# Graph layer with edge aggregation, token mixing, routing and routed expert feed-forward

A Trainium2 kernel in raw Bass, and a series of changes to it. Each change is traced through the code, then its result is given.

The kernel aggregates messages over edges, runs a mixing branch, normalises and routes the nodes, and then walks MT expert tiles of SLOTS slots each. In the expert loop SP loads the raw weights of tile i, ScalarE copies them into a high F32R part, VectorE subtracts to get a low part, and PE sums the three products in TERMS. GPSIMD gathers rows of `xh_dram` by `slot_i` into three `xe` slots and scatters the weighted results from `yb` into `sum_dram` with an accumulating DMA; padding slots address zeroed rows from TRASH on. Counted semaphores order all engines, and `sum_dram` is copied to `out` once `s_add` shows every scatter landed.

## The inputs

The reference program's inputs, by name, type and shape:

~~~text
x: float32 [6250, 256]
src: int32 [100000]
dst: int32 [100000]
edge_weight: float32 [100000]
L0_gnn_weight1: float32 [64, 256]
L0_gnn_weight2: float32 [64, 256]
L0_gnn_gamma: float32 [256]
L0_gnn_beta: float32 [256]
L0_mix_w_qkv: float32 [256, 768]
L0_mix_b_qkv: float32 [768]
L0_mix_kln_g: float32 [32]
L0_mix_kln_b: float32 [32]
L0_mix_vln_g: float32 [32]
L0_mix_vln_b: float32 [32]
L0_mix_w1: float32 [256, 256]
L0_mix_b1: float32 [256]
L0_mix_w2: float32 [256, 256]
L0_mix_b2: float32 [256]
L0_ffn_Wr: float32 [256, 8]
L0_ffn_br: float32 [8]
L0_ffn_ln_g: float32 [8, 256]
L0_ffn_ln_b: float32 [8, 256]
L0_ffn_W1: float32 [8, 256, 1024]
L0_ffn_b1: float32 [8, 1024]
L0_ffn_W2: float32 [8, 1024, 256]
L0_ffn_b2: float32 [8, 256]
~~~

## The kernel

This version passes the check below. Parts that the changes do not touch are left out, as marked.

~~~python
from contextlib import ExitStack
import concourse.bass as bass
from concourse import mybir
P = 128
ALU = mybir.AluOpType
ACT = mybir.ActivationFunctionType
F32 = mybir.dt.float32
F32R = mybir.dt.float32r
BF16 = mybir.dt.bfloat16
I32 = mybir.dt.int32
U32 = mybir.dt.uint32
AX = mybir.AxisListType
EPS = 1e-5
N_ACC = 4
QUAD = 4
MIX_FIRST = 10
MIX_KV = 1.8
MIX_DENSE = 1.05
EARLY = 12
S_QUADS = 3
SLOTS = 256
class Steps:
    def __init__(self, e, sem):
        self.e, self.sem, self.n = e, sem, 0
    def done(self, instruction):
        instruction.then_inc(self.sem, 1)
        self.n += 1
    def wait(self):
        self.e.wait_ge(self.sem, self.n)
def gps_layer(nc, x, src, dst, ew, w_gnn1, w_gnn2, w_qkv, row_bkv, kv_ln, w_mix1, w_mix2, cols_mix,
              row_b2, w_router, row_br, w_up, w_down, cols_expert, row_be, out):
    N, D = x.shape
    E = src.shape[0]
    NX, _, H = w_up.shape
    NT = -(-N // P)
    NP_ = NT * P
    TAIL = N - (NT - 1) * P
    ET = -(-E // P)
    EG = -(-ET // P)
    E_TAIL = E - (ET - 1) * P
    KC = D // P
    HC = H // P
    HD = D // 8
    CH = 512
    NCH = -(-NP_ // CH)
    TRASH = NP_
    ACC_ROWS = NP_ + P
    MT = (NP_ * 2 + NX * (SLOTS - 1)) // SLOTS
    LISTS = MT * SLOTS // P
    DX = D + 4
    CT = 7
    G = NT // CT
    NQ = -(-ET // QUAD)
    Q4 = D // 4
    assert ACC_ROWS * D // P // 512 % 5 == 0
    assert ET % 2 == 0 and NT % CT == 0 and D == 2 * P and TRASH % 64 == 0 and LISTS <= P
    xn_dram = nc.dram_tensor("xn_dram", (NP_, D), F32, kind="Internal").ap()
    acc_dram = [nc.dram_tensor(f"acc{i}_dram", (ACC_ROWS, D), F32, kind="Internal").ap() for i in range(N_ACC)]
    xh_dram = nc.dram_tensor("xh_dram", (TRASH + 2 * P, DX), F32, kind="Internal").ap()
    sum_dram = nc.dram_tensor("sum_dram", (TRASH + 2 * P, D), F32, kind="Internal").ap()
    with ExitStack() as ctx:
        late = ctx.enter_context(ExitStack())
        def sem(name):
            return ctx.enter_context(nc.semaphore("s_" + name))
        def region(name, words, stack=ctx):
            t = stack.enter_context(nc.sbuf_tensor(name, [P, words], F32))
            at = [0]
            def carve(*shape, dtype=F32):
                n = 1
                for s in shape:
                    n *= s
                ap = t[:, at[0]:at[0] + n]
                at[0] += n
                assert at[0] <= words, (name, at[0], words)
# ... lines 75 to 81 left out
            def again():
                at[0] = 0
            carve.again = again
            return carve
        bank = [ctx.enter_context(nc.psum_tensor(f"bank{i}", [P, 512], F32)) for i in range(8)]
# ... lines 87 to 100 left out
        ones = ctx.enter_context(nc.sbuf_tensor("ones", [P, P], F32))
        node = region("node", NT * D)
        X = node(NT, D)
# ... lines 104 to 124 left out
        S = third(S_QUADS * QUAD, P)
        OH = third(2 * QUAD, P)
        B = third(2 * QUAD, P)
        M = third(2 * QUAD, D)
# ... lines 129 to 144 left out
        KV = work(KC, P)
# ... lines 146 to 193 left out
        EDGES, WEIGHTS = 16 * 12, 16 * 7
        def x_landed(c):
            return 32 if c == G - 1 else 16
        def ring_waits(e):
            e.wait_ge(s_xnd[0], 16 * 4)
            e.wait_ge(s_xnd[1], 16 * 3)
            e.wait_ge(s_xnTp, NT)
            e.wait_ge(s_xplus, G)
        def tiles(q):
            return range(q * QUAD, min((q + 1) * QUAD, ET))
        def row_pair(t):
            return t // 2 + 1
# ... lines 206 to 208 left out
        KV_STEPS = 1 + 4 * NT + 2 + 1
# ... lines 210 to 222 left out
        def some(steps, n):
            for _ in range(n):
                next(steps, None)
        def chunk(c):
            lo, hi = c * CH, min((c + 1) * CH, NP_)
            return lo, hi, hi - lo
# ... lines 229 to 234 left out
        USES = 3 * KC + 4
        def mix_bank(n):
            return bank[5 + n % 3]
        quat = [[(0, 1), (1, 1), (2, 1), (3, 1)], [(1, -1), (0, 1), (3, 1), (2, -1)],
                [(2, -1), (3, -1), (0, 1), (1, 1)], [(3, -1), (2, 1), (1, -1), (0, 1)]]
        def ham_block(i, a, b):
            return Hm[i][(a % 2) * Q4:(a % 2 + 1) * Q4, a // 2, b * Q4:(b + 1) * Q4]
        NEGATED = [(i, a, b) for i in range(2) for a in range(4) for b in range(4) if quat[a][b][1] < 0]
# ... lines 243 to 245 left out
        QE = QUAD * P
        q_full = E // QE
        def mix_tensor(e):
# ... lines 249 to 261 left out
            for t in range(NT):
# ... lines 263 to 266 left out
                if t == 0:
                    e.wait_ge(s_bias, 2)
                e.matmul(bank[5][:, :], ones_b, bkv_b, start=False, stop=True).then_inc(s_kvp, 1)
                yield
                yield
# ... lines 272 to 276 left out
            for g in range(2):
                e.wait_ge(s_svd, g + 1)
                if g == 0:
                    e.wait_ge(s_kvcp, NT)
                e.matmul(bank[5][:, g * P:(g + 1) * P], ones[:, :], kvd[:, 0:P], start=True, stop=True).then_inc(s_svp, 1)
                yield
            e.wait_ge(s_kvready, 1)
            for c in range(NCH):
# ... lines 285 to 295 left out
                for m in range(KC):
                    if n >= 3:
                        e.wait_ge(*mix_uses[n - 3])
                    e.wait_ge(s_mqa, KC * c + m + 1)
                    e.matmul(mix_bank(n)[:, 0:w], KV[:, m, :], qT[:, m, 0:w], start=True, stop=True).then_inc(s_mo, 1)
                    n += 1
                    yield
# ... lines 303 to 311 left out
                for j in range(w // P):
                    e.wait_ge(*mix_uses[n - 3])
                    e.wait_ge(s_mha, KC * c + KC)
                    for q in range(KC):
                        e.matmul(mix_bank(n)[:, 0:D], hT_mix[:, q, j * P:(j + 1) * P], Wm2[:, q, :], start=(q == 0), stop=False)
                    e.matmul(mix_bank(n)[:, 0:D], ones_b, b2_b, start=False, stop=True).then_inc(s_mfp, 1)
                    n += 1
                    if j % 2:
                        yield
        def tensor_edges(e):
# ... lines 322 to 329 left out
            e.wait_ge(s_diag, 2)
            e.matmul(bank[2][:, 0:2 * P], ones[:, :], diag.rearrange("p a b -> p (a b)"), start=True, stop=True).then_inc(s_diagp, 1)
            e.wait_ge(s_split, 1)
            for use in range(6):
# ... lines 334 to 341 left out
            e.wait_ge(s_miss, 1)
            e.matmul(bank[2][:, 0:1], ones[:, :], missed, start=True, stop=True).then_inc(s_missp, 1)
            def spread(q):
                if q >= 2:
# ... lines 346 to 387 left out
        def mix_vector(e):
            e.wait_ge(s_w, WEIGHTS)
            ring_waits(e)
            for row, row_b in ((bkv, bkv_b), (b2row, b2_b)):
# ... lines 392 to 402 left out
                vec.wait()
                e.scalar_tensor_tensor(out=row_b, in0=r, scalar=ident[:, 2:3], in1=row_b, op0=ALU.mult, op1=ALU.add).then_inc(s_bias, 1)
                e.wait_ge(s_bias, 1 if row is bkv else 2)
            yield
            d3 = kvd.rearrange("p (g d) -> p g d", d=HD)
# ... lines 408 to 439 left out
            for g in range(2):
                sums = kvar[:, 2 * g:2 * g + 2]
                R, T = kvs[:, g, 0:P], kvs[:, g, P:2 * P]
                vec.wait()
                vec.done(e.tensor_copy(sums, bank[6 + g][:, P:P + 2]))
                vec.wait()
                e.tensor_scalar(kvd[:, 0:P], ident, sums[:, 1:2], None, ALU.mult).then_inc(s_svd, 1)
                e.wait_ge(s_svp, g + 1)
                vec.done(e.tensor_tensor(heads4(R), heads4(bank[5][:, g * P:(g + 1) * P]), gv, ALU.mult))
# ... lines 449 to 487 left out
        def vector_edges(e):
            e.memset(ones[:, :], 1.0).then_inc(s_ones, 1)
            e.memset(zeros, 0.0).then_inc(s_zeros, 1)
            e.wait_ge(s_masks, 1)
            e.tensor_copy(ident_b, ident).then_inc(s_identb, 1)
            e.memset(ones_b, 1.0).then_inc(s_identb, 1)
            e.memset(eps_col, EPS).then_inc(s_identb, 1)
            e.memset(X[:, NT - 1, :], 0.0).then_inc(s_xpad, 1)
            for ap, v in ((raw_src, NP_ - 1), (raw_dst, N - 1), (raw_w, 0.0)):
                e.memset(ap[:, full, :], v).then_inc(s_epad, 1)
            e.memset(raw_dstq[:, 1, :], N - 1).then_inc(s_epad, 1)
            e.memset(bkv, 0.0).then_inc(s_wz, 1)
            e.memset(b2row, 0.0).then_inc(s_wz, 1)
            for c in range(G):
# ... lines 502 to 508 left out
                vec.wait()
                e.tensor_scalar(ve[:, a:b], mv[:, a:b, 1], EPS, None, ALU.add).then_inc(s_ve, 1)
                e.wait_ge(s_root, c + 1)
                e.reciprocal(rstd[:, a:b], ve[:, a:b]).then_inc(s_rstd, 1)
# ... lines 513 to 537 left out
            for h in range(2):
                e.tensor_scalar(diag[:, h, :], ident, least[:, h:h + 1], None, ALU.mult).then_inc(s_diag, 1)
            e.wait_ge(s_diagp, 1)
            e.tensor_copy(base_row, bank[2][:, 0:2 * P]).then_inc(s_base, 1)
# ... lines 542 to 563 left out
            def select(q):
# ... lines 565 to 569 left out
                e.tensor_tensor(S[:, at:at + n, :], bank[q % 2][:, 0:n * P].rearrange("p (a b) -> p a b", a=n),
                                src_c[:, lo:lo + n].unsqueeze(2).broadcast_to((P, n, P)), ALU.is_equal).then_inc(s_select, 1)
                if q >= 2:
                    e.wait_ge(s_bt, q - 1)
# ... lines 574 to 583 left out
            def indices(q):
                lo, hi = tiles(q)[0], tiles(q)[-1] + 1
                e.wait_ge(s_dup, q + 1)
                vec.done(e.scalar_tensor_tensor(out=dup[:, lo:hi], in0=dup[:, lo:hi], scalar=1.0, in1=trash_minus[:, lo:hi],
                                                op0=ALU.min, op1=ALU.mult))
                vec.wait()
                e.tensor_tensor(put_i[:, lo:hi], dup[:, lo:hi], src_c[:, lo:hi], ALU.add).then_inc(s_idx, 1)
# ... lines 591 to 647 left out
        def scalar_edges(e):
            e.wait_ge(s_epad, 3)
            for ap, dram in ((raw_src, src), (raw_dst, dst), (raw_w, ew)):
                e.dma_start(ap[:, 0:full, :], dram[0:e_full].rearrange("(g t j) -> t g j", t=P, j=P)).then_inc(s_edges, 16)
                e.dma_start(ap[0:last_rows, full, :],
                            dram[e_full:e_full + last_rows * P].rearrange("(t j) -> t j", j=P)).then_inc(s_edges, 16)
# ... lines 654 to 676 left out
            def between(q):
                n = len(tiles(q))
                e.wait_ge(s_bt, q + 1)
                if q >= 2:
                    e.wait_ge(s_sum, row_pair(tiles(q - 2)[-2]))
                e.activation(B[:, (q % 2) * QUAD:(q % 2) * QUAD + n, :].rearrange("p a b -> p (a b)"), bank[2][:, 0:n * P],
                             ACT.Copy).then_inc(s_Bs, 1)
# ... lines 684 to 701 left out
            for _ in mixer:
                pass
        def iota_mask(e, ap, op, step):
            return e.affine_select(out=ap, in_=ones[:, :], compare_op=op, fill=0.0, base=0,
                                   pattern=[[step, P]], channel_multiplier=-step)
        def gpsimd_edges(e):
            e.wait_ge(s_ones, 1)
            iota_mask(e, ident, ALU.is_equal, -1).then_inc(s_masks, 1)
            iota_mask(e, before, ALU.is_gt, 1).then_inc(s_masks, 1)
            iota_mask(e, after_, ALU.is_gt, -1).then_inc(s_masks, 1)
            e.iota(trash_col, [[0, 1]], base=TRASH, channel_multiplier=1,
                   allow_small_or_imprecise_dtypes=True).then_inc(s_masks, 1)
            e.iota(iota8, [[1, 8]], base=0, channel_multiplier=0, allow_small_or_imprecise_dtypes=True).then_inc(s_masks, 1)
            e.iota(iota_p, [[1, P]], base=0, channel_multiplier=0, allow_small_or_imprecise_dtypes=True).then_inc(s_masks, 1)
            for c in range(G):
                a, b = c * CT, (c + 1) * CT
                e.wait_ge(s_xn, b)
                e.tensor_tensor(X[:, a:b, :], X[:, a:b, :], xn_ring[:, c % 2], ALU.add).then_inc(s_xplus, 1)
            for q in range(NQ):
                e.wait_ge(s_idx, q + 1)
                for t in tiles(q):
# ... lines 723 to 728 left out
                    e.indirect_dma_start(acc_dram[i], bass.IndirectOffsetOnAxis(put_i[:, t:t + 1], 0), M[:, t % (2 * QUAD), :],
                                         None, compute_op=ALU.add).then_inc(s_put[i], 16)
        def sync_edges(e):
            xt = x[0:(NT - 1) * P, :].rearrange("(t p) d -> p t d", p=P)
# ... lines 733 to 737 left out
            PIECE = ACC_ROWS * D // P // 512 // 5
            def fill(n):
                i, j = n // 5, n % 5
                rows = acc_dram[i].rearrange("(p r) d -> p (r d)", p=P).rearrange("p (a b) -> p a b", b=512)
                e.dma_start(rows[:, j * PIECE:(j + 1) * PIECE, :],
                            zeros.unsqueeze(1).broadcast_to((P, PIECE, 512))).then_inc(s_acc0[i], 16)
            e.wait_ge(s_zeros, 1)
            for c in range(G):
# ... lines 746 to 752 left out
            def window(q):
                if q >= 3:
                    e.wait_ge(s_sum, row_pair(tiles(q - 3)[-2]))
                row = e.value_load(base_i[0:1, q:q + 1], min_val=0, max_val=NP_ - P)
                e.dma_start(win[:, q % 3, :], xn_dram[bass.ds(row, P), :]).then_inc(s_win[q % 3], 16)
            e.wait_ge(s_base, 2)
            ring_waits(e)
# ... lines 760 to 785 left out
        def if_missed(e):
            return e.If(e.value_load(missed_i[0:1, 0:1], min_val=0, max_val=E) != 0)
        def wait_added(e, t):
            e.wait_ge(added[t % N_ACC], 16 * (t // N_ACC + 1))
        with nc.Block() as block:
            @block.tensor
            def _(e):
                with if_missed(e):
                    def sum_missed(t):
# ... lines 795 to 798 left out
                        e.matmul(bank[3 + t % 2][:, 0:D], OH[:, t % 2, :], win[:, t % 3, :],
                                 start=True, stop=True).then_inc(second_sum, 1)
                    for t in range(ET):
                        if t >= 2:
# ... lines 803 to 811 left out
            def _(e):
                with if_missed(e):
                    e.tensor_scalar(far, dst_rel, float(P), None, ALU.is_ge).then_inc(second_table, 1)
                    e.wait_ge(second_table, 1)
                    e.scalar_tensor_tensor(out=far, in0=dst_rel, scalar=0.0, in1=far,
# ... lines 817 to 827 left out
                    for t in range(ET):
# ... lines 829 to 831 left out
                        e.tensor_scalar(OH[:, t % 2, :], bank[t % 2][:, 0:P], src_c[:, t:t + 1], missing[:, t:t + 1],
                                        ALU.is_equal, ALU.mult).then_inc(second_select, 1)
            @block.scalar
            def _(e):
# ... lines 836 to 843 left out
            def _(e):
                with if_missed(e):
                    def put_missed(t):
                        e.wait_ge(second_row, t + 1)
                        if t >= N_ACC:
                            wait_added(e, t - N_ACC)
                        e.indirect_dma_start(acc_dram[t % N_ACC], bass.IndirectOffsetOnAxis(put_i[:, t:t + 1], 0),
                                             M[:, QUAD + t % 2, :], None, compute_op=ALU.add).then_inc(added[t % N_ACC], 16)
                    e.wait_ge(second_table, 5)
                    for t in range(ET):
                        if t >= 3:
                            e.wait_ge(second_sum, t - 2)
                        e.indirect_dma_start(win[:, t % 3, :], None, xn_dram,
                                             bass.IndirectOffsetOnAxis(dst_ci[:, t:t + 1], 0)).then_inc(got[t % 3], 16)
                        if t:
                            put_missed(t - 1)
                    put_missed(ET - 1)
            @block.sync
            def _(e):
                with if_missed(e):
                    for t in range(ET - N_ACC, ET):
                        wait_added(e, t)
# ... lines 866 to 884 left out
        L = work(NT, NX)
# ... lines 886 to 907 left out
        endf = work(NX)
        base = work(NX)
        tile_start = work(MT)
        tcmp = work(MT, NX)
        hot_lo = work(4, 2 * P // 2).bitcast(BF16).rearrange("p s (i n) -> p s i n", i=2)
        hot = work(4, 2 * LISTS // 2).bitcast(BF16).rearrange("p s (i n) -> p s i n", i=2)
        hot_hi = work(4, 4 * LISTS // 2).bitcast(BF16).rearrange("p s (i v n) -> p s i v n", i=2, v=2)
        iota_b = work(P // 2).bitcast(BF16)
        slot_f = work(LISTS)
        slot_t = work(LISTS)
        slot_pad = work(LISTS // 2, 2)
        s_accl = [sem(f"accl{i}") for i in range(3)]
        s_accs, s_accp, s_newT, s_o1p, s_o1 = sem("accs"), sem("accp"), sem("newT"), sem("o1p"), sem("o1")
        s_bst, s_bnv, s_bnr, s_bn, s_tanh = sem("bst"), sem("bnv"), sem("bnr"), sem("bn"), sem("tanh")
        s_tok, s_brz, s_rw, s_xtra = sem("tok"), sem("brz"), sem("rw"), sem("xtra")
        s_o2p, s_x2, s_ve2, s_root2 = sem("o2p"), sem("xsum"), sem("ve2"), sem("root2")
        s_z, s_zp, s_zT, s_lg = sem("z"), sem("zp"), sem("zT"), sem("lg")
# ... lines 925 to 927 left out
        s_xhd = [sem(f"xhd{i}") for i in range(3)]
        s_flat, s_rank, s_tst, s_tex = sem("flat"), sem("rank"), sem("tst"), sem("tex")
        s_hot, s_hota, s_list = sem("hot"), sem("hota"), sem("list")
        s_slot = sem("slot")
        pairs = -(-NT // 2)
        def in_pair(u):
            return range(2 * u, min(2 * u + 2, NT))
        products = [[u // 2 - 1] if u % 2 == 0 and u else [] for u in range(pairs)]
        measures = [[u // 2 - 1] if u % 2 and u > 1 else [] for u in range(pairs)]
        def group(g):
            return range(g * CT, (g + 1) * CT)
# ... lines 939 to 941 left out
        def nth_root(norm, g):
            return roots.index((norm, g)) + 1
        def landed_rows(e):
            for i in range(3):
                e.wait_ge(s_xhd[i], 16 * len(range(i, G, 3)))
        def tensor_nodes(e):
# ... lines 948 to 979 left out
            def turn(t):
                e.wait_ge(s_z, t + 1)
                if t >= 3:
                    e.wait_ge(s_zT, t - 2)
                for q in range(KC):
                    k = e.transpose(bank[(3, 6, 7)[t % 3]][:, q * P:(q + 1) * P], xh[t // CT % 3][:, t % CT, q * P:(q + 1) * P], ident)
                k.then_inc(s_zp, 1)
            def logit(t):
# ... lines 988 to 992 left out
                for q in range(KC):
                    e.matmul(pl, zT[:, t % 2, q, :], Wr[:, q, :], start=(q == 0), stop=False)
                e.matmul(pl, ones[:, :], brow, start=False, stop=True).then_inc(s_lg, 1)
            for t in range(2 * CT):
                second_product(t)
# ... lines 998 to 1008 left out
            e.matmul(bank[0][:, 0:NT * NX], ones[:, :], flat, start=True, stop=True)
            e.matmul(bank[1][:, 0:NT * NX], before, flat, start=True, stop=True).then_inc(s_rank, 1)
            e.wait_ge(s_zT, NT)
            for t in range(NT):
# ... lines 1013 to 1019 left out
        def vector_nodes(e):
            def measure(c):
                lo, hi = c * CH, min((c + 1) * CH, N)
                for m in range(KC):
                    e.wait_ge(s_o1, KC * c + m + 1)
                    e.bn_stats(bst[:, m, c, :], out1T[:, m, lo:hi]).then_inc(s_bst, 1)
# ... lines 1026 to 1041 left out
            vec.wait()
            e.tensor_scalar(bsc, bmv[:, :, 1], EPS, None, ALU.add).then_inc(s_bnv, 1)
            e.wait_ge(s_bnr, 1)
            vec.done(e.reciprocal(bsc, bsc))
# ... lines 1046 to 1062 left out
            def second_sum(t):
                e.wait_ge(s_o2p, t + 1)
                e.tensor_tensor(X[:, t, :], X[:, t, :], bank[t % 3][:, 0:D], ALU.add).then_inc(s_x2, 1)
            def norm_variance(a, b):
                vec.wait()
                e.tensor_scalar(ve[:, a:b], mv[:, a:b, 1], EPS, None, ALU.add).then_inc(s_ve2, 1)
            def norm_inverse(norm, g):
                a, b = g * CT, (g + 1) * CT
                e.wait_ge(s_root2, nth_root(norm, g))
                vec.done(e.reciprocal(rstd[:, a:b], ve[:, a:b]))
                vec.wait()
            def first_norm(g):
                norm_inverse(1, g)
                if g >= 3:
                    e.wait_ge(s_xhd[g % 3], 16 * (g // 3))
                for t in group(g):
                    e.tensor_scalar(xh[g % 3][:, t - g * CT, 0:D], X[:, t, :], mv[:, t, 0:1], rstd[:, t:t + 1],
                                    ALU.subtract, ALU.mult).then_inc(s_z, 1)
# ... lines 1081 to 1172 left out
            vec.wait()
            e.wait_ge(s_tst, 1)
            vec.done(e.tensor_tensor(tcmp, tile_start.unsqueeze(2).broadcast_to((P, MT, NX)),
                                     endf.unsqueeze(1).broadcast_to((P, MT, NX)), ALU.is_ge))
# ... lines 1177 to 1180 left out
            vec.wait()
            e.tensor_copy(tex_i, tex).then_inc(s_tex, 1)
            vec.done(e.tensor_tensor(base, endf, tot, ALU.subtract))
            vec.done(e.tensor_tensor(place, place, cnt, ALU.subtract))
# ... lines 1185 to 1204 left out
            for t in range(NT):
                s = t % 4
                if t >= 4:
                    e.wait_ge(s_list, t - 3)
                e.tensor_tensor(hot[:, s], iota_b[:, 0:LISTS].unsqueeze(1).broadcast_to((P, 2, LISTS)),
                                pos_hi[:, t, :].unsqueeze(2).broadcast_to((P, 2, LISTS)), ALU.is_equal).then_inc(s_hot, 1)
                e.tensor_tensor(hot_lo[:, s], iota_b.unsqueeze(1).broadcast_to((P, 2, P)),
                                pos_lo[:, t, :].unsqueeze(2).broadcast_to((P, 2, P)), ALU.is_equal).then_inc(s_hot, 1)
            e.wait_ge(s_list, NT)
            vec.done(e.tensor_scalar(slot_f, bank[7][:, 0:LISTS], 64.0, float(TRASH), ALU.mult, ALU.add))
            vec.wait()
            vec.done(e.tensor_tensor(slot_f, slot_f, bank[7][:, LISTS:2 * LISTS], ALU.add))
            vec.wait()
            e.wait_ge(s_tst, 2)
            vec.done(e.scalar_tensor_tensor(out=slot_t, in0=slot_f, scalar=float(TRASH), in1=slot_pad.rearrange("p a b -> p (a b)"),
                                            op0=ALU.is_equal, op1=ALU.mult))
            vec.wait()
            e.tensor_tensor(slot_i, slot_f, slot_t, ALU.max).then_inc(s_slot, 1)
        def scalar_nodes(e):
            def first_evict(c):
                lo, hi, w = chunk(c)
                for m in range(KC):
                    e.wait_ge(s_o1p, KC * c + m + 1)
                    e.activation(out1T[:, m, lo:hi], bank[4 + (2 * c + m) % 4][:, 0:w], ACT.Copy).then_inc(s_o1, 1)
            evicted = 0
            for u in range(pairs):
                for t in in_pair(u):
                    e.wait_ge(s_accp, t + 1)
                    e.activation(newT[:, :, t * P:(t + 1) * P], bank[t % 4][:, 0:2 * P].rearrange("p (k n) -> p k n", k=KC),
                                 ACT.Copy).then_inc(s_newT, 1)
                for c in products[u]:
                    first_evict(c)
                    evicted += 1
            for c in range(evicted, NCH):
                first_evict(c)
            e.wait_ge(s_bnv, 1)
            e.activation(bsc, bsc, ACT.Sqrt).then_inc(s_bnr, 1)
            for half in range(2):
                rows = slice(TRASH + half * P, TRASH + (half + 1) * P)
                e.dma_start(xh_dram[rows, :], zeros[:, 0:DX]).then_inc(s_xtra, 16)
                e.dma_start(sum_dram[rows, :], zeros[:, 0:D]).then_inc(s_xtra, 16)
            e.wait_ge(s_bn, 1)
            for c in range(NCH):
                lo, hi, w = chunk(c)
                for m in range(KC):
                    k = e.activation(out1T[:, m, lo:hi], out1T[:, m, lo:hi], ACT.Tanh, bias=bbi[:, m:m + 1], scale=bsc[:, m:m + 1])
                k.then_inc(s_tanh, 1)
            def norm_root(norm, g):
                a, b = g * CT, (g + 1) * CT
                e.wait_ge(s_ve2, nth_root(norm, g))
                e.activation(ve[:, a:b], ve[:, a:b], ACT.Sqrt).then_inc(s_root2, 1)
            norm_root(1, 0)
            norm_root(1, 1)
            for g in range(G):
                a, b = g * CT, (g + 1) * CT
                for t in group(g):
                    e.wait_ge(s_zp, t + 1)
                    if t >= 2:
                        e.wait_ge(s_lg, t - 1)
                    e.activation(zT[:, t % 2], bank[(3, 6, 7)[t % 3]][:, 0:2 * P].rearrange("p (k n) -> p k n", k=KC),
                                 ACT.Copy).then_inc(s_zT, 1)
                norm_root(2, g)
                if g + 2 < G:
                    norm_root(1, g + 2)
                e.wait_ge(s_sm, 2 * g + 2)
                e.activation(L[:, a:b], L[:, a:b], ACT.Exp)
                e.activation(prob[:, a:b], prob[:, a:b], ACT.Exp).then_inc(s_exp, 1)
            for t in range(NT):
                s = t % 4
                e.wait_ge(s_hot, 2 * t + 1)
                if t >= 4:
                    e.wait_ge(s_list, t - 3)
                for v, part in enumerate((token_hi, token_lo)):
                    k = e.activation(hot_hi[:, s, :, v, :], hot[:, s], ACT.Copy, scale=part[:, t:t + 1])
                k.then_inc(s_hota, 1)
        def gpsimd_nodes(e):
            e.wait_ge(s_bn, 1)
            e.iota(token, [[P, NT]], base=0, channel_multiplier=1).then_inc(s_tok, 1)
            e.iota(tile_start, [[SLOTS, MT]], base=0, channel_multiplier=0,
                   allow_small_or_imprecise_dtypes=True).then_inc(s_tst, 1)
            e.iota(slot_pad, [[0, LISTS // 2], [P, 2]], base=TRASH, channel_multiplier=1,
                   allow_small_or_imprecise_dtypes=True).then_inc(s_tst, 1)
        def sync_nodes(e):
            e.wait_ge(s_mfin, NT)
            e.wait_ge(s_mh, KC * NCH)
            e.wait_ge(s_mfp, NT)
            e.wait_ge(s_mha, KC * NCH)
            e.wait_ge(s_ham, 1)
            for u in range(pairs):
                n = len(in_pair(u))
                if u >= 3:
                    e.wait_ge(s_accp, in_pair(u - 3)[-1] + 1)
                for i in range(N_ACC):
                    e.dma_start(accs[:, u % 3, i, 0:n * D].rearrange("p (t d) -> p t d", d=D),
                                acc_dram[i][2 * u * P:(2 * u + n) * P, :].rearrange("(t p) d -> p t d", p=P)).then_inc(s_accl[u % 3], 16)
            e.wait_ge(s_brz, 1)
            e.dma_start(brow[0:1, :], row_br.rearrange("(a n) -> a n", a=1)).then_inc(s_rw, 16)
            e.dma_start(Wr, w_router.rearrange("(k p) n -> p k n", p=P)).then_inc(s_rw, 16)
            def summed(g):
                e.wait_ge(s_x2, CT * (g + 1))
                e.dma_start(sum_dram[g * CT * P:(g + 1) * CT * P, :].rearrange("(t p) d -> p t d", p=P),
                            X[:, g * CT:(g + 1) * CT, :]).then_inc(s_sumd, 16)
            def normed(g):
                e.wait_ge(s_wgt, g + 1)
                e.wait_ge(s_xh, g + 1)
                e.wait_ge(s_idf, g + 1)
                e.dma_start(xh_dram[g * CT * P:(g + 1) * CT * P, :].rearrange("(t p) d -> p t d", p=P),
                            xh[g % 3]).then_inc(s_xhd[g % 3], 16)
            summed(0)
            summed(1)
            for g in range(G):
                if g + 2 < G:
                    summed(g + 2)
                if g:
                    normed(g - 1)
            normed(G - 1)
# ... lines 1321 to 1326 left out
        up = ctx.enter_context(nc.sbuf_tensor("up_parts", [P, 4 * KC * H + 2 * 2 * KC * SLOTS], F32R))
        down = ctx.enter_context(nc.sbuf_tensor("down_parts", [P, 4 * HC * D + 2 * HC * SLOTS], F32R))
        def parts(tensor, at, n, a, b):
            return tensor[:, at:at + n * a * b].rearrange("p (n a b) -> p n a b", n=n, a=a)
        W1s = parts(up, 0, 4, KC, H)
        xTs = parts(up, 4 * KC * H, 4, KC, SLOTS)
        W2s = parts(down, 0, 4, HC, D)
        hTs = parts(down, 4 * HC * D, 2, HC, SLOTS)
        node.again()
        xe = node(3, 2, DX)
        ecol = node(3, 2 * KC + HC)
        erow = node(3, D)
        xf = node(KC, SLOTS)
        hf = node(2, 2 * SLOTS)
        yb = node(2, 2, D)
        wsel = node(2, 4)
        s_w1 = [sem(f"w1{i}") for i in range(2)]
        s_w2 = [sem(f"w2{i}") for i in range(2)]
        s_ec = [sem(f"ec{i}") for i in range(3)]
        s_xe = [sem(f"xe{i}") for i in range(3)]
        s_w1h, s_w2h, s_w1l, s_w2l = sem("w1h"), sem("w2h"), sem("w1l"), sem("w2l")
        s_xeT, s_xf, s_xl, s_wr, s_ws = sem("xeT"), sem("xf"), sem("xl"), sem("wr"), sem("ws")
        s_l1, s_g, s_hh, s_hl, s_l2 = sem("l1"), sem("g"), sem("hh"), sem("hl"), sem("l2")
        s_y, s_add, s_out = sem("y"), sem("add"), sem("out")
        TERMS = ((0, 0), (0, 1), (1, 0))
        WIDE = 1024
        WIDES = KC * H // WIDE
        def flat_part(Ws, i, half, j):
            w = Ws[:, 2 * (i % 2) + half].rearrange("p a b -> p (a b)")
            return w[:, j * WIDE:(j + 1) * WIDE]
        def flat_raw(W, i, j):
            return W[:, i % 2].rearrange("p a b -> p (a b)")[:, j * WIDE:(j + 1) * WIDE]
        def tensor_experts(e):
            def rows_in(i):
                e.wait_ge(s_xe[i % 3], 32 * (i // 3 + 1))
                if i:
                    e.wait_ge(s_xf, i)
                for q in range(KC):
                    for c in range(2):
                        k = e.transpose(bank[0][:, q * SLOTS + c * P:q * SLOTS + (c + 1) * P], xe[:, i % 3, c, q * P:(q + 1) * P], ident)
                k.then_inc(s_xeT, 1)
            e.wait_ge(s_slot, 1)
            rows_in(0)
            for i in range(MT):
                b = i % 2
                e.wait_ge(s_xl, i + 1)
                e.wait_ge(s_w1l, WIDES * (i + 1))
                for h in range(HC):
                    if i and h % 2 == 0:
                        e.wait_ge(s_g, HC * (i - 1) + h + 2)
                    ps = bank[1 + (h // 2) % 4][:, (h % 2) * SLOTS:(h % 2 + 1) * SLOTS]
                    for q in range(KC):
                        for wp, xp in TERMS:
                            k = e.matmul(ps, W1s[:, 2 * b + wp, q, h * P:(h + 1) * P], xTs[:, 2 * b + xp, q, :],
                                         start=(q == 0 and (wp, xp) == TERMS[0]), stop=(q == KC - 1 and (wp, xp) == TERMS[-1]))
                    k.then_inc(s_l1, 1)
                if i + 1 < MT:
                    rows_in(i + 1)
                e.wait_ge(s_w2l, WIDES * (i + 1))
                if i:
                    e.wait_ge(s_y, 2 * i)
                for h in range(HC):
                    if h % 2 == 0:
                        e.wait_ge(s_hl, 4 * i + h // 2 + 1)
                    for c in range(2):
                        for hp, wp in TERMS:
                            k = e.matmul(bank[5 + c][:, 0:D], hTs[:, hp, h, c * P:(c + 1) * P], W2s[:, 2 * b + wp, h, :],
                                         start=(h == 0 and hp == 0 and wp == 0), stop=(h == HC - 1 and hp == 1))
                k.then_inc(s_l2, 1)
        def vector_experts(e):
            def low(i, W, Ws, high, done, j):
                e.wait_ge(high, WIDES * (i + 1))
                e.tensor_tensor(flat_part(Ws, i, 1, j), flat_raw(W, i, j), flat_part(Ws, i, 0, j).bitcast(F32),
                                ALU.subtract).then_inc(done, 1)
            def rows_in(i):
                b = i % 2
                e.wait_ge(s_xf, i + 1)
                if i >= 2:
                    e.wait_ge(s_l1, HC * (i - 1))
                vec.done(e.tensor_copy(xTs[:, 2 * b], xf))
                vec.wait()
                e.tensor_tensor(xTs[:, 2 * b + 1], xf, xTs[:, 2 * b].bitcast(F32), ALU.subtract).then_inc(s_xl, 1)
                ws = wsel[:, b, :].rearrange("p (c n) -> p c n", n=2)
                e.wait_ge(s_xe[i % 3], 32 * (i // 3 + 1))
                if i >= 2:
                    e.wait_ge(s_y, 2 * (i - 1))
                e.tensor_scalar(ws, xe[:, i % 3, :, D + 2:D + 4], tex[:, i:i + 1], None, ALU.is_equal).then_inc(s_wr, 1)
                e.wait_ge(s_wr, 2 * i + 1)
                e.tensor_tensor(ws, ws, xe[:, i % 3, :, D:D + 2], ALU.mult).then_inc(s_wr, 1)
                e.wait_ge(s_wr, 2 * i + 2)
                e.tensor_tensor(wsel[:, b, 0:4:2], wsel[:, b, 0:4:2], wsel[:, b, 1:4:2], ALU.add).then_inc(s_ws, 1)
            e.wait_ge(s_o2p, NT)
            e.wait_ge(s_slot, 1)
            landed_rows(e)
            e.wait_ge(s_exp, G)
            for j in range(WIDES):
                low(0, W1, W1s, s_w1h, s_w1l, j)
            rows_in(0)
            for j in range(WIDES):
                low(0, W2, W2s, s_w2h, s_w2l, j)
            for i in range(MT):
                b = i % 2
                for j in range(4):
                    two = hTs[:, :, 2 * j:2 * j + 2, :].rearrange("p n a b -> p n (a b)")
                    e.wait_ge(s_hh, 4 * i + j + 1)
                    if i:
                        e.wait_ge(s_l2, i)
                    e.tensor_tensor(two[:, 1], hf[:, j % 2, :], two[:, 0].bitcast(F32), ALU.subtract).then_inc(s_hl, 1)
                    if i + 1 < MT and j % 2:
                        low(i + 1, W1, W1s, s_w1h, s_w1l, j // 2)
                if i + 1 < MT:
                    rows_in(i + 1)
                    for j in range(WIDES):
                        low(i + 1, W2, W2s, s_w2h, s_w2l, j)
                for c in range(2):
                    e.wait_ge(s_l2, i + 1)
                    e.wait_ge(s_ec[i % 3], 32 * (i // 3 + 1))
                    if i >= 2 and c == 0:
                        e.wait_ge(s_add, 16 * 2 * (i - 1))
                    vec.done(e.tensor_tensor(yb[:, b, c, :], bank[5 + c][:, 0:D], erow[:, i % 3, :], ALU.add))
                    vec.wait()
                    e.wait_ge(s_ws, i + 1)
                    e.tensor_scalar(yb[:, b, c, :], yb[:, b, c, :], wsel[:, b, 2 * c:2 * c + 1], None, ALU.mult).then_inc(s_y, 1)
        def scalar_experts(e):
            def high(i, W, Ws, loaded, done):
                e.wait_ge(loaded[i % 2], 16 * (i // 2 + 1))
                for j in range(WIDES):
                    k = e.activation(flat_part(Ws, i, 0, j), flat_raw(W, i, j), ACT.Copy)
                    k.then_inc(done, 1)
            def rows_in(i):
                e.wait_ge(s_xeT, i + 1)
                e.wait_ge(s_ec[i % 3], 32 * (i // 3 + 1))
                if i:
                    e.wait_ge(s_xl, i)
                for q in range(KC):
                    k = e.activation(xf[:, q, :], bank[0][:, q * SLOTS:(q + 1) * SLOTS], ACT.Identity,
                                     bias=ecol[:, i % 3, KC + q:KC + q + 1], scale=ecol[:, i % 3, q:q + 1])
                k.then_inc(s_xf, 1)
            e.wait_ge(s_o2p, NT)
            high(0, W1, W1s, s_w1, s_w1h)
            rows_in(0)
            e.wait_ge(s_slot, 1)
            landed_rows(e)
            high(0, W2, W2s, s_w2, s_w2h)
            high(1, W1, W1s, s_w1, s_w1h)
            for i in range(MT):
                for j in range(4):
                    e.wait_ge(s_l1, HC * i + 2 * j + 2)
                    if 4 * i + j >= 2:
                        e.wait_ge(s_hl, 4 * i + j - 1)
                    for u in (2 * j, 2 * j + 1):
                        e.activation(hf[:, j % 2, (u % 2) * SLOTS:(u % 2 + 1) * SLOTS],
                                     bank[1 + j % 4][:, (u % 2) * SLOTS:(u % 2 + 1) * SLOTS], ACT.Gelu,
                                     bias=ecol[:, i % 3, 2 * KC + u:2 * KC + u + 1]).then_inc(s_g, 1)
                    e.wait_ge(s_g, HC * i + 2 * j + 2)
                    if i:
                        e.wait_ge(s_l2, i)
                    e.activation(hTs[:, 0, 2 * j:2 * j + 2, :].rearrange("p a b -> p (a b)"), hf[:, j % 2, :],
                                 ACT.Copy).then_inc(s_hh, 1)
                if i + 1 < MT:
                    rows_in(i + 1)
                    high(i + 1, W2, W2s, s_w2, s_w2h)
                if i + 2 < MT:
                    e.wait_ge(s_l1, HC * (i + 1))
                    high(i + 2, W1, W1s, s_w1, s_w1h)
        def gpsimd_experts(e):
            def gather(i):
                if i >= 3:
                    e.wait_ge(s_xeT, i - 2)
                    e.wait_ge(s_wr, 2 * (i - 2))
                for c in range(2):
                    e.indirect_dma_start(xe[:, i % 3, c, :], None, xh_dram,
                                         bass.IndirectOffsetOnAxis(slot_i[:, 2 * i + c:2 * i + c + 1], 0)).then_inc(s_xe[i % 3], 16)
            e.wait_ge(s_slot, 1)
            e.wait_ge(s_xtra, 64)
            landed_rows(e)
            e.wait_ge(s_sumd, 16 * G)
            e.wait_ge(s_z, NT)
            for i in range(3):
                gather(i)
            for i in range(MT):
                if 3 <= i + 2 < MT:
                    gather(i + 2)
                for c in range(2):
                    n = 2 * i + c
                    e.wait_ge(s_y, n + 1)
                    if i and c == 0:
                        e.wait_ge(s_add, 16 * 2 * i)
                    e.indirect_dma_start(sum_dram, bass.IndirectOffsetOnAxis(slot_i[:, n:n + 1], 0), yb[:, i % 2, c, :], None,
                                         compute_op=ALU.add).then_inc(s_add, 16)
        def sync_experts(e):
            def load(i):
                b = i % 2
                if i >= 2:
                    e.wait_ge(s_w1l, WIDES * (i - 1))
                    e.wait_ge(s_w2l, WIDES * (i - 1))
                if i >= 3:
                    e.wait_ge(s_y, 2 * (i - 2))
                x_ = e.value_load(tex_i[0:1, i:i + 1], min_val=0, max_val=NX - 1)
                e.dma_start(W1[:, b], w_up[bass.ds(x_, 1), :, :].rearrange("a (k p) n -> p (a k) n", p=P)).then_inc(s_w1[b], 16)
                e.dma_start(ecol[:, i % 3, :], cols_expert[bass.ds(x_, 1), :, :].rearrange("a p n -> (a p) n")).then_inc(s_ec[i % 3], 16)
                e.dma_start(erow[:, i % 3, :], row_be[bass.ds(x_, 1), :].broadcast_to((P, D))).then_inc(s_ec[i % 3], 16)
                e.dma_start(W2[:, b], w_down[bass.ds(x_, 1), :, :].rearrange("a (k p) n -> p (a k) n", p=P)).then_inc(s_w2[b], 16)
            e.wait_ge(s_tex, 1)
            e.wait_ge(s_sumd, 16 * G)
            e.wait_ge(s_z, NT)
            landed_rows(e)
            for i in range(MT):
                load(i)
            e.wait_ge(s_add, 16 * 2 * MT)
            copy_out(e, (0, 2))
            e.wait_ge(s_out, 16 * 4)
        def copy_out(e, pieces):
            step = N * D // 4
            for i in pieces:
                o_, s_ = (a.rearrange("n d -> (n d)")[i * step:(i + 1) * step].rearrange("(a b) -> a b", a=80) for a in (out, sum_dram))
                e.dma_start(o_, s_).then_inc(s_out, 16)
# ... lines 1544 to 1547 left out
        sync_experts(nc.sync)
        nc.scalar.wait_ge(s_add, 16 * 2 * MT)
        copy_out(nc.scalar, (1, 3))
        nc.scalar.wait_ge(s_out, 16 * 4)
def kernel(x, src, dst, edge_weight, L0_gnn_weight1, L0_gnn_weight2, L0_gnn_gamma, L0_gnn_beta, L0_mix_w_qkv,
# ... lines 1553 to 1559 left out
    def col(v):
        return np.asarray(v).reshape(-1, P).T
    bq3 = np.asarray(L0_mix_b_qkv).reshape(heads, 3, hd)
    NX = L0_ffn_W1.shape[0]
# ... lines 1564 to 1577 left out
    args = [nc.dram_tensor(n, a.shape, mybir.dt.from_np(a.dtype), kind="ExternalInput").ap() for n, a in arrays.items()]
    out = nc.dram_tensor("out", tuple(x.shape), F32, kind="ExternalOutput").ap()
# ... lines 1580 to 1583 left out
~~~

## The check

Each version is built for the chip and then run in the instruction-level simulator with its race detector on. The run must end, and the outputs must be finite and agree with the reference within bounds. A version can fail by a data race (a PSUM bank conflict among them), a semaphore race, a deadlock, NaN or inf, wrong values, a read of memory that it has not written, or a refusal by the build. The simulator fills memory that was never written with NaN and refuses most reads of bytes that still belong to an earlier tile.

## Change 1, to the kernel above

~~~diff
--- before.py
+++ after.py
@@ -1239,10 +1239,8 @@
                 first_evict(c)
             e.wait_ge(s_bnv, 1)
             e.activation(bsc, bsc, ACT.Sqrt).then_inc(s_bnr, 1)
-            for half in range(2):
-                rows = slice(TRASH + half * P, TRASH + (half + 1) * P)
-                e.dma_start(xh_dram[rows, :], zeros[:, 0:DX]).then_inc(s_xtra, 16)
-                e.dma_start(sum_dram[rows, :], zeros[:, 0:D]).then_inc(s_xtra, 16)
+            e.dma_start(xh_dram[TRASH:TRASH + P, :], zeros[:, 0:DX]).then_inc(s_xtra, 16)
+            e.dma_start(sum_dram[TRASH:TRASH + P, :], zeros[:, 0:D]).then_inc(s_xtra, 16)
             e.wait_ge(s_bn, 1)
             for c in range(NCH):
                 lo, hi, w = chunk(c)
@@ -1349,13 +1347,11 @@
         s_l1, s_g, s_hh, s_hl, s_l2 = sem("l1"), sem("g"), sem("hh"), sem("hl"), sem("l2")
         s_y, s_add, s_out = sem("y"), sem("add"), sem("out")
         TERMS = ((0, 0), (0, 1), (1, 0))
-        WIDE = 1024
-        WIDES = KC * H // WIDE
-        def flat_part(Ws, i, half, j):
+        def flat_part(Ws, i, half, j=None):
             w = Ws[:, 2 * (i % 2) + half].rearrange("p a b -> p (a b)")
-            return w[:, j * WIDE:(j + 1) * WIDE]
+            return w if j is None else w[:, j * CH:(j + 1) * CH]
         def flat_raw(W, i, j):
-            return W[:, i % 2].rearrange("p a b -> p (a b)")[:, j * WIDE:(j + 1) * WIDE]
+            return W[:, i % 2].rearrange("p a b -> p (a b)")[:, j * CH:(j + 1) * CH]
         def tensor_experts(e):
             def rows_in(i):
                 e.wait_ge(s_xe[i % 3], 32 * (i // 3 + 1))
@@ -1370,7 +1366,7 @@
             for i in range(MT):
                 b = i % 2
                 e.wait_ge(s_xl, i + 1)
-                e.wait_ge(s_w1l, WIDES * (i + 1))
+                e.wait_ge(s_w1l, 4 * (i + 1))
                 for h in range(HC):
                     if i and h % 2 == 0:
                         e.wait_ge(s_g, HC * (i - 1) + h + 2)
@@ -1382,7 +1378,7 @@
                     k.then_inc(s_l1, 1)
                 if i + 1 < MT:
                     rows_in(i + 1)
-                e.wait_ge(s_w2l, WIDES * (i + 1))
+                e.wait_ge(s_w2l, 4 * (i + 1))
                 if i:
                     e.wait_ge(s_y, 2 * i)
                 for h in range(HC):
@@ -1395,7 +1391,7 @@
                 k.then_inc(s_l2, 1)
         def vector_experts(e):
             def low(i, W, Ws, high, done, j):
-                e.wait_ge(high, WIDES * (i + 1))
+                e.wait_ge(high, 4 * (i + 1))
                 e.tensor_tensor(flat_part(Ws, i, 1, j), flat_raw(W, i, j), flat_part(Ws, i, 0, j).bitcast(F32),
                                 ALU.subtract).then_inc(done, 1)
             def rows_in(i):
@@ -1419,10 +1415,10 @@
             e.wait_ge(s_slot, 1)
             landed_rows(e)
             e.wait_ge(s_exp, G)
-            for j in range(WIDES):
+            for j in range(4):
                 low(0, W1, W1s, s_w1h, s_w1l, j)
             rows_in(0)
-            for j in range(WIDES):
+            for j in range(4):
                 low(0, W2, W2s, s_w2h, s_w2l, j)
             for i in range(MT):
                 b = i % 2
@@ -1432,11 +1428,11 @@
                     if i:
                         e.wait_ge(s_l2, i)
                     e.tensor_tensor(two[:, 1], hf[:, j % 2, :], two[:, 0].bitcast(F32), ALU.subtract).then_inc(s_hl, 1)
-                    if i + 1 < MT and j % 2:
-                        low(i + 1, W1, W1s, s_w1h, s_w1l, j // 2)
+                    if i + 1 < MT:
+                        low(i + 1, W1, W1s, s_w1h, s_w1l, j)
                 if i + 1 < MT:
                     rows_in(i + 1)
-                    for j in range(WIDES):
+                    for j in range(4):
                         low(i + 1, W2, W2s, s_w2h, s_w2l, j)
                 for c in range(2):
                     e.wait_ge(s_l2, i + 1)
@@ -1450,7 +1446,7 @@
         def scalar_experts(e):
             def high(i, W, Ws, loaded, done):
                 e.wait_ge(loaded[i % 2], 16 * (i // 2 + 1))
-                for j in range(WIDES):
+                for j in range(4):
                     k = e.activation(flat_part(Ws, i, 0, j), flat_raw(W, i, j), ACT.Copy)
                     k.then_inc(done, 1)
             def rows_in(i):
@@ -1518,8 +1514,8 @@
             def load(i):
                 b = i % 2
                 if i >= 2:
-                    e.wait_ge(s_w1l, WIDES * (i - 1))
-                    e.wait_ge(s_w2l, WIDES * (i - 1))
+                    e.wait_ge(s_w1l, 4 * (i - 1))
+                    e.wait_ge(s_w2l, 4 * (i - 1))
                 if i >= 3:
                     e.wait_ge(s_y, 2 * (i - 2))
                 x_ = e.value_load(tex_i[0:1, i:i + 1], min_val=0, max_val=NX - 1)
~~~

The change zeroes one P-row block past TRASH in xh_dram and sum_dram instead of two, and splits expert weights in four CH-wide pieces instead of WIDES wide ones. Two things are to be checked: whether the pieces of flat_part and flat_raw cover each weight tile with matching counts on s_w1h, s_w2h, s_w1l and s_w2l, and whether s_xtra reaches the count that gpsimd_experts waits for.

`D == 2 * P` makes KC 2, and the four passes over `2 * j:2 * j + 2` walk HC = 8 blocks, so H is 1024 and a weight tile has KC * H = 2048 columns. Four pieces of CH = 512 cover them. `high` and `low` each increment once per piece, so all four semaphores gain 4 per tile, and every wait on them now counts 4 per tile. This place holds.

`scalar_nodes` starts two transfers on `s_xtra`, 16 each, which end at 32. `gpsimd_experts` still has `e.wait_ge(s_xtra, 64)` ahead of its first gather, so GPSIMD stops and `s_xe[0]` stays 0. PE in `rows_in(0)` waits for `s_xe[0]` at 32, so `s_xeT` stays 0. ScalarE's `rows_in(0)` waits for `s_xeT` at 1, so `s_xf` stays 0, and VectorE's `rows_in(0)` waits for `s_xf` at 1. SP's `load(2)` waits for `s_w2l`, which VectorE's `low` for W2 gives after that wait. No engine can move.

A second fault lies behind that wait: `slot_pad` still sends odd lists to TRASH + P + p, rows this code no longer zeroes. No gather is issued to read them.

Verdict: it deadlocks.

Result: the version deadlocked.

~~~text
DeadlockException: Deadlock detected!
simulate(): machine quiescent with 25 timeline(s) still parked — deadlock:
  core 0 I-40537: parked on DeviceAcquire { device: Engine { engine: PE, component: WAIT_STAGE }, role: OTHER, parts: DeviceParts { mask: 65535, mode: 0 } }
  core 0 I-40537: parked on SemWait { wait: SyncWait { sync_type: semaphore, id: 236, ant_name: Some("s_xe0"), wait_mode: sem_ge_imm, wait_value: Some(32), wait_reg: None }, receive_overhead_ns: 29 }
  core 0 I-40538: parked on DeviceAcquire { device: Engine { engine: PE, component: WAIT_STAGE }, role: OTHER, parts: DeviceParts { mask: 65535, mode: 0 } }
  core 0 I-40539: parked on DeviceAcquire { device: Engine { engine: PE, component: WAIT_STAGE }, role: OTHER, parts: DeviceParts { mask: 65535, mode: 0 } }
[cut]
~~~

## Change 2, to the kernel above

~~~diff
--- before.py
+++ after.py
@@ -1282,8 +1282,6 @@
             e.iota(token, [[P, NT]], base=0, channel_multiplier=1).then_inc(s_tok, 1)
             e.iota(tile_start, [[SLOTS, MT]], base=0, channel_multiplier=0,
                    allow_small_or_imprecise_dtypes=True).then_inc(s_tst, 1)
-            e.iota(slot_pad, [[0, LISTS // 2], [P, 2]], base=TRASH, channel_multiplier=1,
-                   allow_small_or_imprecise_dtypes=True).then_inc(s_tst, 1)
         def sync_nodes(e):
             e.wait_ge(s_mfin, NT)
             e.wait_ge(s_mh, KC * NCH)
~~~

The change removes from gpsimd_nodes the iota that writes slot_pad and increments s_tst, and leaves the other two iotas as they were. Two things are to be checked: whether s_tst reaches every count that vector_nodes waits for, and whether slot_pad is written before the scalar_tensor_tensor that computes slot_t reads it.

`vector_nodes` waits on `s_tst` twice: at 1 before `tcmp`, and at 2 before `slot_t`. `gpsimd_nodes` now adds to it once, on the `tile_start` iota; the `token` iota counts on `s_tok`. The first wait passes. At `e.wait_ge(s_tst, 2)` the count is 1 and GPSIMD has already passed its iotas, so VectorE stops.

The increment of `s_slot` stands behind that stop, on the write of `slot_i`. PE and GPSIMD both open their expert part with `e.wait_ge(s_slot, 1)` and stay there. ScalarE reaches `rows_in(0)` and waits for `s_xeT` at 1, which PE's transposes would give. SP issues `load(0)` and `load(1)`; `load(2)` waits for `s_w1l` at WIDES * 1 = 2, which VectorE's `low` would give after its stop. All five engines wait, the other four in the end on VectorE.

The removed iota also wrote `slot_pad`, so the `scalar_tensor_tensor` would find no trash rows there. That instruction comes after the wait and is not reached.

Verdict: it deadlocks.

Result: the version deadlocked.

~~~text
DeadlockException: Deadlock detected!
simulate(): machine quiescent with 7 timeline(s) still parked — deadlock:
  The program has branches, so an instruction said to be still to come may never run.
  Core 0: DVE is stuck at I-39789 (TensorScalarPtr, kernel.py:1219): s_tst (Sem223) is 1 and must be >= 2. Everything found on this core that adds to it has run; PL I-40363 (Iota, kernel.py:1283) is the last in program order.
  Core 0: ACT is stuck at I-49436 (EventSemaphore, just before kernel.py:1460): s_xeT (Sem243) is 0 and must be >= 1. PE I-40541 (Matmult, kernel.py:1364) would add 1, but comes 4 instructions after I-40537, where PE is stuck; 55 more instructions would add to it.
[cut]
~~~

## Change 3, to the kernel above

~~~diff
--- before.py
+++ after.py
@@ -1349,13 +1349,11 @@
         s_l1, s_g, s_hh, s_hl, s_l2 = sem("l1"), sem("g"), sem("hh"), sem("hl"), sem("l2")
         s_y, s_add, s_out = sem("y"), sem("add"), sem("out")
         TERMS = ((0, 0), (0, 1), (1, 0))
-        WIDE = 1024
-        WIDES = KC * H // WIDE
-        def flat_part(Ws, i, half, j):
+        def flat_part(Ws, i, half, j=None):
             w = Ws[:, 2 * (i % 2) + half].rearrange("p a b -> p (a b)")
-            return w[:, j * WIDE:(j + 1) * WIDE]
+            return w if j is None else w[:, j * CH:(j + 1) * CH]
         def flat_raw(W, i, j):
-            return W[:, i % 2].rearrange("p a b -> p (a b)")[:, j * WIDE:(j + 1) * WIDE]
+            return W[:, i % 2].rearrange("p a b -> p (a b)")[:, j * CH:(j + 1) * CH]
         def tensor_experts(e):
             def rows_in(i):
                 e.wait_ge(s_xe[i % 3], 32 * (i // 3 + 1))
@@ -1370,7 +1368,7 @@
             for i in range(MT):
                 b = i % 2
                 e.wait_ge(s_xl, i + 1)
-                e.wait_ge(s_w1l, WIDES * (i + 1))
+                e.wait_ge(s_w1l, 4 * (i + 1))
                 for h in range(HC):
                     if i and h % 2 == 0:
                         e.wait_ge(s_g, HC * (i - 1) + h + 2)
@@ -1382,7 +1380,7 @@
                     k.then_inc(s_l1, 1)
                 if i + 1 < MT:
                     rows_in(i + 1)
-                e.wait_ge(s_w2l, WIDES * (i + 1))
+                e.wait_ge(s_w2l, 4 * (i + 1))
                 if i:
                     e.wait_ge(s_y, 2 * i)
                 for h in range(HC):
@@ -1395,7 +1393,7 @@
                 k.then_inc(s_l2, 1)
         def vector_experts(e):
             def low(i, W, Ws, high, done, j):
-                e.wait_ge(high, WIDES * (i + 1))
+                e.wait_ge(high, 4 * (i + 1))
                 e.tensor_tensor(flat_part(Ws, i, 1, j), flat_raw(W, i, j), flat_part(Ws, i, 0, j).bitcast(F32),
                                 ALU.subtract).then_inc(done, 1)
             def rows_in(i):
@@ -1419,10 +1417,10 @@
             e.wait_ge(s_slot, 1)
             landed_rows(e)
             e.wait_ge(s_exp, G)
-            for j in range(WIDES):
+            for j in range(4):
                 low(0, W1, W1s, s_w1h, s_w1l, j)
             rows_in(0)
-            for j in range(WIDES):
+            for j in range(4):
                 low(0, W2, W2s, s_w2h, s_w2l, j)
             for i in range(MT):
                 b = i % 2
@@ -1432,11 +1430,11 @@
                     if i:
                         e.wait_ge(s_l2, i)
                     e.tensor_tensor(two[:, 1], hf[:, j % 2, :], two[:, 0].bitcast(F32), ALU.subtract).then_inc(s_hl, 1)
-                    if i + 1 < MT and j % 2:
-                        low(i + 1, W1, W1s, s_w1h, s_w1l, j // 2)
+                    if i + 1 < MT:
+                        low(i + 1, W1, W1s, s_w1h, s_w1l, j)
                 if i + 1 < MT:
                     rows_in(i + 1)
-                    for j in range(WIDES):
+                    for j in range(4):
                         low(i + 1, W2, W2s, s_w2h, s_w2l, j)
                 for c in range(2):
                     e.wait_ge(s_l2, i + 1)
@@ -1450,7 +1448,7 @@
         def scalar_experts(e):
             def high(i, W, Ws, loaded, done):
                 e.wait_ge(loaded[i % 2], 16 * (i // 2 + 1))
-                for j in range(WIDES):
+                for j in range(4):
                     k = e.activation(flat_part(Ws, i, 0, j), flat_raw(W, i, j), ACT.Copy)
                     k.then_inc(done, 1)
             def rows_in(i):
@@ -1518,8 +1516,8 @@
             def load(i):
                 b = i % 2
                 if i >= 2:
-                    e.wait_ge(s_w1l, WIDES * (i - 1))
-                    e.wait_ge(s_w2l, WIDES * (i - 1))
+                    e.wait_ge(s_w1l, 4 * (i - 1))
+                    e.wait_ge(s_w2l, 4 * (i - 1))
                 if i >= 3:
                     e.wait_ge(s_y, 2 * (i - 2))
                 x_ = e.value_load(tex_i[0:1, i:i + 1], min_val=0, max_val=NX - 1)
~~~

The change splits each expert weight tile into four CH-wide pieces instead of WIDES pieces of WIDE columns, and runs one W1 low step in every pass of the j loop. Two things are to be checked: whether the four pieces cover the tile and agree with every wait on s_w1h, s_w2h, s_w1l and s_w2l, and whether matmuls have finished with the W1s half that low overwrites at j = 0.

KC is 2 and the four passes over `2 * j:2 * j + 2` make HC 8, so a weight tile has KC * H = HC * D = 2048 columns, which is four pieces of CH = 512. `high` and `low` increment once per piece, 4 per tile. PE waits for 4 * (i + 1), `low` waits for 4 * (i + 1), and `load(i)` waits for 4 * (i - 1), tiles 0 to i - 2. The pieces and counts agree.

In iteration i at j = 0, `low(i + 1, W1, ...)` writes the low half last used by tile i - 1. VectorE has by then waited for `s_hh` at 4 * i + 1. ScalarE's copy that gives this count comes after its wait for `s_l1` at HC * i + 2. The Trainium skill's TensorE page states that matmuls complete in program order, so that count includes all 8 groups of tile i - 1.

`low` also waits for `s_w1h` at 4 * (i + 2). `high(i + 1, W1, ...)` stands ahead of that copy in ScalarE's queue, so the wait is met without iteration i moving further.

Verdict: it passes the check.

Result: the version passed the check.
